# Two transformer layers: attention, quantised feed-forward, mixture of experts

A Trainium2 kernel in raw Bass, and a series of changes to it. Each change is traced through the code, then its result is given.

The kernel runs its phases in the order of `PHASES`, and the residual stream is held in `core.x`, except that the expert outputs are added to its copy in `acc`. In `attention_phase` every engine loops over `B` = 4 batches: PE transposes 8 tiles, projects them and transposes the split operands in `A`, while Scalar and Vector move results between PSUM and SBUF. Pool applies rope in the first attention, forms the residues in `rest` that split queries and keys into three bf16 parts, and fills `Vg` for each group of 4 heads. For each group, PE forms the scores for the maxima, the scores for the exponentials and the weighted sums, Scalar takes the exponentials, and Vector takes the maxima and normalises. Buffers such as `qk`, `A`, `E` and the PSUM banks are reused by parity, and explicit semaphore counts order all accesses.

## The inputs

The reference program's inputs, by name, type and shape:

~~~text
L0_attn_x: float32 [4, 1024, 256]
L0_attn_wq: float32 [256, 256]
L0_attn_wk: float32 [256, 256]
L0_attn_wv: float32 [256, 256]
L0_attn_wo: float32 [256, 256]
L0_ffn_wq_gate: int32 [704, 256]
L0_ffn_s_gate: float32 [704]
L0_ffn_wq_up: int32 [704, 256]
L0_ffn_s_up: float32 [704]
L0_ffn_wq_down: int32 [256, 704]
L0_ffn_s_down: float32 [256]
L1_attn_W_qkv: float32 [256, 768]
L1_attn_W_o: float32 [256, 256]
L1_ffn_w_norm: float32 [256]
L1_ffn_w_router: float32 [256, 32]
L1_ffn_w_gate: float32 [32, 256, 176]
L1_ffn_w_up: float32 [32, 256, 176]
L1_ffn_w_down: float32 [32, 176, 256]
L1_ffn_sw_gate: float32 [256, 704]
L1_ffn_sw_up: float32 [256, 704]
L1_ffn_sw_down: float32 [704, 256]
L1_ffn_w_shared_gate: float32 [256, 1]
~~~

## The kernel

This version passes the check below. Parts that the changes do not touch are left out, as marked.

~~~python
from contextlib import ExitStack
import concourse.bass as bass
from concourse import mybir
import numpy as np
F32 = mybir.dt.float32
BF16 = mybir.dt.bfloat16
I32 = mybir.dt.int32
U32 = mybir.dt.uint32
ALU = mybir.AluOpType
ACT = mybir.ActivationFunctionType
AX = mybir.AxisListType
P = 128
B, T, D = 4, 1024, 256
NTOK = B * T
NT = NTOK // P
TPB = T // P
KC = D // P
NH, HD = 16, 16
FF = 704
FB = -(-FF // P)
NE, TOPK, CAP, EF = 32, 4, 128, 176
EH = EF // 2
CT = 4
NCH = NT // CT
CW = CT * P
TRASH = P
ZERO_POINT = 128.0
LN_EPS, RMS_EPS = 1e-5, 1e-6
NEG = -1e30
VW = 32
ROPE = HD // 2
CONST = {}
# ... lines 33 to 37 left out
NCONST = _at
def hid(j):
    return min(P, FF - j * P)
def constants():
# ... lines 42 to 50 left out
    put("expert", np.tile(np.arange(NE), (P, 1)))
    put("token", p[:, None] + P * np.arange(NT)[None, :])
    put("slot", NTOK + np.tile(p[:, None], (1, NE)))
# ... lines 54 to 59 left out
    put("slopes", np.tile(np.stack(parts + parts, 1).reshape(-1), (P, 1)))
    put("kbase", np.tile(np.repeat(P * (np.arange(TPB) - TPB // 2), 3), (P, 1)))
    put("kpos", np.tile(p[:, None], (1, 3)))
# ... lines 63 to 69 left out
class Core:
    def __init__(self, nc, ctx, dram):
        self.nc, self.dram, self.sems = nc, dram, []
        def sb(name, shape, dt=F32):
            return ctx.enter_context(nc.sbuf_tensor(name, shape, dt))
# ... lines 75 to 89 left out
    def const(self, name):
        lo, hi = CONST[name]
        return self.consts[:, lo:hi]
def scope(core, ctx):
    nc = core.nc
    def sb(name, shape, dt=F32):
        return ctx.enter_context(nc.sbuf_tensor(name, shape, dt))
    def ps(name, shape, dt=F32):
        return ctx.enter_context(nc.psum_tensor(name, shape, dt))
    def sem(name):
        core.sems.append(nc.alloc_semaphore(name=name))
        return core.sems[-1]
    return sb, ps, sem
def prepare_phase(core):
    nc, dram = core.nc, core.dram
    with ExitStack() as ctx:
# ... lines 106 to 138 left out
        with nc.Block() as block:
            @block.sync
            def _(sp):
                sp.dma_start(core.consts[:], dram["consts"]).then_inc(c_in, 16)
                for q, s, a, b in (("L0_ffn_wq_gate", "L0_ffn_s_gate", qg, sg), ("L0_ffn_wq_up", "L0_ffn_s_up", qu, su)):
                    full = (FB - 1) * P
                    sp.dma_start(a[:, 0:FB - 1, :], dram[q][0:full, :].rearrange("(j p) d -> p j d", p=P)).then_inc(q_in, 16)
                    sp.dma_start(a[0:hid(FB - 1), FB - 1, :], dram[q][full:FF, :]).then_inc(q_in, 16)
                sp.dma_start(qd[:], dram["L0_ffn_wq_down"].rearrange("(k p) f -> p k f", p=P)).then_inc(q_in, 16)
                for w, name in enumerate(("L0_attn_wq", "L0_attn_wk", "L0_attn_wv", "L0_attn_wo")):
                    sp.dma_start(wn[:, w], dram[name].rearrange("(m p) d -> p m d", p=P)).then_inc(w_in, 16)
            @block.gpsimd
            def _(pool):
                full = (FB - 1) * P
                for s, b in (("L0_ffn_s_gate", sg), ("L0_ffn_s_up", su)):
                    v = dram[s].rearrange("(f a) -> f a", a=1)
                    pool.dma_start(b[:, 0:FB - 1].rearrange("p (j a) -> p j a", a=1),
                                   v[0:full].rearrange("(j p) a -> p j a", p=P)).then_inc(s_in, 16)
                    pool.dma_start(b[0:hid(FB - 1), FB - 1:FB], v[full:FF]).then_inc(s_in, 16)
                pool.dma_start(sd[:].rearrange("p (k a) -> p k a", a=1),
                               dram["L0_ffn_s_down"].rearrange("(k p a) -> p k a", p=P, a=1)).then_inc(s_in, 16)
            @block.scalar
            def _(act):
                for b in range(B):
                    act.dma_start(core.x[:, b * TPB:(b + 1) * TPB, :],
                                  dram["L0_attn_x"][b].rearrange("(i p) d -> p i d", p=P)).then_inc(x_in, 16)
                for n in range(1, len(jobs) // 4, 2):
                    act.wait_ge(turned, n + 1)
                    for i in range(4):
                        _, rows, cols, dst = jobs[4 * n + i]
                        last = nc.scalar.activation(dst, tp[n % 4][0:cols, i, 0:rows], ACT.Copy)
                    last.then_inc(kept, 1)
# ... lines 171 to 200 left out
            def _(pe):
                pe.wait_ge(c_in, 16)
                for n in range(len(jobs) // 4):
                    if 4 * n < nq:
                        pe.wait_ge(deq, 2 * FB + KC)
                    else:
                        pe.wait_ge(w_in, 16 * 4)
                    if n >= 4:
                        k = n - 4
                        pe.wait_ge(stat if k % 2 == 0 else kept, k // 2 + 1)
                    for i in range(4):
                        src, rows, cols, _ = jobs[4 * n + i]
                        last = nc.tensor.transpose(tp[n % 4][0:cols, i, 0:rows], src, core.const("ident")[0:rows, 0:rows])
                    last.then_inc(turned, 1)
# ... lines 215 to 283 left out
            def _(act):
                nc.scalar.activation(core.rstd[:], core.mv[:, :, 1], ACT.Sqrt, bias=core.eps[:, 0:1]).then_inc(root, 1)
                def keep_xT(c, s):
                    for b in range(2):
                        act.wait_ge(turned, c * CT + 2 * b + 2)
                        nc.scalar.activation(xT[:, s, :, b * 2 * P:(b + 1) * 2 * P], tp[:, b], ACT.Copy).then_inc(xT_ready, 1)
                def silus(c):
                    for j in range(FB):
                        r = hid(j)
                        act.wait_ge(gu_ready, c * FB + j + 1)
                        act.wait_ge(h_ready, c * FB + max(j - 1, 0))
                        nc.scalar.activation(silu[0:r, j % 2, :], gate[0:r, j % 2, :], ACT.Tanh, scale=0.5).then_inc(silu_ready, 1)
                keep_xT(0, 0)
                with act.Fori(0, NCH // 2 - 1) as it:
                    for s in range(2):
                        c = it * 2 + s
                        silus(c)
                        keep_xT(c + 1, 1 - s)
                silus(NCH - 2)
                keep_xT(NCH - 1, 1)
                silus(NCH - 1)
# ... lines 305 to 359 left out
def mixture_dense_phase(core, tag, acc, load):
    nc, dram = core.nc, core.dram
    NR = NE + 1
    with ExitStack() as ctx:
# ... lines 364 to 409 left out
        STEPS = 15
        with nc.Block() as block:
            @block.sync
            def _(sp):
# ... lines 414 to 427 left out
                with sp.Fori(0, NCH) as c:
                    sp.wait_ge(normed, (c + 1) * CT)
                    sp.dma_start(dram["xn"][bass.ds(c * CW, CW), :].rearrange("(i p) d -> p i d", p=P), xn[:]).then_inc(xn_sent, 16)
                    sp.wait_ge(x_done, (c + 1) * CT)
                    sp.dma_start(acc[bass.ds(c * CW, CW), :].rearrange("(i p) d -> p i d", p=P),
                                 core.x[:, bass.ds(c * CT, CT), :]).then_inc(acc_sent, 16)
                sp.wait_ge(xn_sent, 16 * NCH)
                sp.wait_ge(acc_sent, 16 * NCH)
            @block.gpsimd
            def _(pool):
                pool.wait_ge(tables, 48)
                with pool.Fori(0, NCH) as c:
                    pool.wait_ge(dest_ready, c + 1)
                    pool.sem_inc(posted, 1)
                    for i in range(CT):
                        for k in range(TOPK):
                            nc.gpsimd.indirect_dma_start(
                                out=dram["table"], out_offset=bass.IndirectOffsetOnAxis(ap=dest[:, i, k:k + 1], axis=0),
                                in_=entry[:, i, k, :], in_offset=None,
                                bounds_check=NE * CAP - 1, oob_is_err=False).then_inc(placed, 16)
                pool.wait_ge(placed, 16 * NCH * CT * TOPK)
            @block.tensor
            def _(pe):
# ... lines 451 to 547 left out
            def _(dve):
# ... lines 549 to 600 left out
                def link(c, instruction):
                    nonlocal done
                    done += 1
                    instruction.then_inc(route, 1)
                    dve.wait_ge(route, c * STEPS + done)
                def shift_logits(c):
                    dve.wait_ge(logit_s, c + 1)
# ... lines 608 to 670 left out
def experts_phase(core, tag, acc):
    nc, dram = core.nc, core.dram
    with ExitStack() as ctx:
# ... lines 674 to 706 left out
        with nc.Block() as block:
            @block.sync
            def _(sp):
                sp.dma_start(table[:], dram["table"].rearrange("(e s) w -> s e w", e=NE)).then_inc(small_in, 16)
                sp.dma_start(wn[:].rearrange("p (k a) -> p k a", a=1),
                             dram["L1_ffn_w_norm"].rearrange("(k p a) -> p k a", p=P, a=1)).then_inc(small_in, 16)
                def load(e, s):
                    for w, name in enumerate(("L1_ffn_w_gate", "L1_ffn_w_up")):
                        sp.dma_start(wgu[:, s, :, w * EF:(w + 1) * EF],
                                     dram[name][bass.ds(e, 1)].rearrange("a (k p) f -> p (a k) f", p=P)).then_inc(w_slot[s], 16)
                    sp.dma_start(wd[:, s], dram["L1_ffn_w_down"][bass.ds(e, 1)].rearrange("a (h f) d -> f (a h) d", h=2)).then_inc(w_slot[s], 16)
                load(0, 0)
                load(1, 1)
                with sp.Fori(1, NE // 2) as it:
                    for s in range(2):
                        sp.wait_ge(dn_s, it * 2 + s - 1)
                        load(it * 2 + s, s)
            @block.gpsimd
            def _(pool):
                def gather(e, s):
                    pool.wait_ge(gidx_s, e + 1)
                    pool.sem_inc(posted, 1)
                    nc.gpsimd.indirect_dma_start(out=xg[:, s, :], out_offset=None, in_=dram["xn"],
                                                 in_offset=bass.IndirectOffsetOnAxis(ap=gidx[:, s:s + 1], axis=0),
                                                 bounds_check=NTOK + TRASH - 1, oob_is_err=True).then_inc(gathered[s], 16)
                def add(e, s):
                    pool.wait_ge(y_s, e + 1)
                    pool.wait_ge(added, 16 * e)
                    pool.sem_inc(posted, 1)
                    nc.gpsimd.indirect_dma_start(out=acc, out_offset=bass.IndirectOffsetOnAxis(ap=sidx[:, s:s + 1], axis=0),
                                                 in_=ys[:, s, :], in_offset=None, compute_op=ALU.add,
                                                 bounds_check=NTOK + TRASH - 1, oob_is_err=True).then_inc(added, 16)
                gather(0, 0)
                gather(1, 1)
                with pool.Fori(0, NE // 2 - 1) as it:
                    for s in range(2):
                        add(it * 2 + s, s)
                        gather(it * 2 + s + 2, s)
                add(NE - 2, 0)
                add(NE - 1, 1)
                pool.wait_ge(added, 16 * NE)
            @block.tensor
            def _(pe):
# ... lines 750 to 786 left out
            def _(act):
                act.wait_ge(small_in, 32)
                def keep(e, s):
                    act.wait_ge(turned, e + 1)
                    for k in range(KC):
                        last = nc.scalar.activation(xgT[:, s, k, :], tp[:, s, k * P:(k + 1) * P], ACT.Copy, scale=wn[:, k:k + 1])
                    last.then_inc(xgT_s, 1)
                def body(it, e, s, more):
                    act.wait_ge(gu_s, e + 1)
                    nc.scalar.activation(silu[:, s, :], gu[:, s, 0:EF], ACT.Tanh, scale=0.5).then_inc(silu_s, 1)
                    if more:
                        keep(e + 1, 1 - s)
                    act.wait_ge(h_turned, e + 1)
                    nc.scalar.activation(hT[:, s], ht[0:EH, s, 0:2 * P].rearrange("p (h c) -> p h c", h=2), ACT.Copy).then_inc(hT_s, 1)
                keep(0, 0)
                pairs(act, body)
            @block.vector
            def _(dve):
                dve.wait_ge(small_in, 32)
                for e in range(2):
                    nc.vector.tensor_copy(gidx[:, e:e + 1], table[:, e, 0:1]).then_inc(gidx_s, 1)
                def weigh(e, s):
                    dve.wait_ge(dn_s, e + 1)
                    if not (isinstance(e, int) and e < 2):
                        dve.wait_ge(added, 16 * (e - 1))
                    nc.vector.tensor_copy(sidx[:, s:s + 1], at(table, e)[:, 0:1])
                    nc.vector.tensor_scalar(ys[:, s, :], dn[:, s, 0:D], at(table[:].bitcast(F32), e)[:, 1:2], 0.25,
                                            ALU.mult, ALU.mult).then_inc(y_s, 1)
                def body(it, e, s, more):
                    dve.wait_ge(silu_s, e + 1)
                    nc.vector.scalar_tensor_tensor(out=silu2[:, s, :], in0=silu[:, s, :], scalar=1.0, in1=gu[:, s, 0:EF],
                                                   op0=ALU.add, op1=ALU.mult).then_inc(silu2_s, 1)
                    dve.wait_ge(silu2_s, e + 1)
                    nc.vector.tensor_tensor(h[:, s, :], silu2[:, s, :], gu[:, s, EF:2 * EF], ALU.mult).then_inc(h_s, 1)
                    if not (isinstance(e, int) and e >= NE - 2):
                        dve.wait_ge(gathered[s], 16 * (it + 1))
                        nc.vector.tensor_copy(gidx[:, s:s + 1], at(table, e + 2)[:, 0:1]).then_inc(gidx_s, 1)
                    weigh(e, s)
                pairs(dve, body)
# ... lines 826 to 833 left out
            def _(sp):
                for b in range(B):
                    sp.dma_start(core.x[:, b * TPB:(b + 1) * TPB, :],
                                 acc[b * T:(b + 1) * T, :].rearrange("(i p) d -> p i d", p=P)).then_inc(back[b], 16)
            @block.vector
            def _(dve):
                for t in range(NT):
                    if t % TPB == 0:
                        dve.wait_ge(back[t // TPB], 16)
                    last = nc.vector.bn_stats(bn[:, t, :], core.x[:, t, :])
                last.then_inc(stats, 1)
                dve.wait_ge(stats, 1)
                for t in range(NT):
                    nc.vector.bn_aggr(core.mv[:, t, :], bn[:, t, :])
def spread(ap, axis, n):
    u = ap.unsqueeze(axis)
    shape = list(u.shape)
    shape[axis] = n
    return u.to_broadcast(shape)
def attention_phase(core, tag, second):
    nc, dram = core.nc, core.dram
    W = 6 * HD + (6 if second else 0)
    WM = W + 3
    GH = 4
    NG = NH // GH
    HALF = 512
    QH = T // HALF
    KPH = HALF // P
    units = [(h, kt, max(0, kt - KPH * h) * P if second else 0)
             for h in range(QH) for kt in range(KPH * (h + 1) if second else TPB)]
    U = len(units)
# ... lines 865 to 867 left out
    C = len(chunks)
    beside = [C * min(u, U - 2) // (U - 2) for u in range(U + 1)]
    NV = 2
    with ExitStack() as ctx:
# ... lines 872 to 878 left out
        A = sb(tag + "A", [P, 2, 2, NH, W], BF16)
        QT = sb(tag + "QT", [WM, NH, T], BF16)
        KT = sb(tag + "KT", [WM, NH, T], BF16)
        V = sb(tag + "V", [P, TPB, NH, HD])
        Vg = sb(tag + "Vg", [P, TPB, GH, VW])
        E = sb(tag + "E", [P, 2, GH, HALF])
# ... lines 885 to 897 left out
        ident, ident_b = core.const("ident"), core.ident_b
        names = ("w_in ones consts_b root scales normed turned xT_kept qkv qk_kept v_kept roped part1 rested "
                 "part2 parts ops_turned ops_dve ops_act chunk_done reduced v_group m_step m_turned mT_kept m_rows "
                 "scored exps pv y_kept y_turned y_step y_normed out_turned yT_kept out_done x_done stats aggregated")
        S = {n: sem(tag + n) for n in names.split()}
        (w_in, ones, consts_b, root, scales, normed, turned, xT_kept, qkv, qk_kept, v_kept, roped, part1, rested,
         part2, parts, ops_turned, ops_dve, ops_act, chunk_done, reduced, v_group, m_step, m_turned, mT_kept, m_rows,
         scored, exps, pv, y_kept, y_turned, y_step, y_normed, out_turned, yT_kept, out_done, x_done,
         stats, aggregated) = (S[n] for n in names.split())
        def tile_bank(i):
            return bank[:, (i // 2) % 2, :].rearrange("p (k h c) -> p k h c", k=KC, h=2)
        def ops_bank(n):
            return bank[:, 5 + n % 2, :].bitcast(BF16).rearrange("p (h c) -> p h c", h=8)
        def before(b, per_batch, n):
            return b * per_batch + max(n, 0)
        with nc.Block() as block:
            @block.sync
            def _(sp):
                if second:
                    sp.dma_start(core.wqkvT[:], dram["L1_attn_W_qkv"].rearrange("(k p) e -> p k e", p=P)).then_inc(w_in, 16)
                    sp.dma_start(core.woT[:], dram["L1_attn_W_o"].rearrange("(k p) e -> p k e", p=P)).then_inc(w_in, 16)
                def rows(b, g):
                    sp.wait_ge(mT_kept, b * NG + g + 1)
                    for j in range(GH):
                        h = g * GH + j
                        dst = QT[W:WM, h, :].rearrange("r (q c) -> r q c", c=P)
                        sp.dma_start(dst, mT[j * 3 * TPB:(j + 1) * 3 * TPB, :]).then_inc(m_rows, 16)
                with sp.Fori(0, B) as b:
                    for g in range(NG):
                        rows(b, g)
            @block.gpsimd
            def _(pool):
                def rope(b, i):
                    tab = core.const("rope").rearrange("p (i s r) -> p i s r", i=TPB, s=2)
                    z = qk[:, i % 2]
                    pool.wait_ge(qk_kept, b * TPB + i + 1)
                    pool.wait_ge(roped, b * 2 * TPB + 2 * i)
                    H2 = ROPE // 2
                    nc.gpsimd.tensor_tensor(rot[:, 1, :, 0:H2], z[:, :, H2:ROPE], spread(tab[:, i, 1, 0:H2], 1, 2 * NH), ALU.mult)
                    nc.gpsimd.tensor_tensor(rot[:, 1, :, H2:ROPE], z[:, :, 0:H2], spread(tab[:, i, 1, H2:ROPE], 1, 2 * NH), ALU.mult)
                    nc.gpsimd.tensor_tensor(rot[:, 0, :, :], z[:, :, 0:ROPE], spread(tab[:, i, 0, :], 1, 2 * NH),
                                            ALU.mult).then_inc(roped, 1)
                    pool.wait_ge(roped, b * 2 * TPB + 2 * i + 1)
                    nc.gpsimd.tensor_tensor(z[:, :, 0:ROPE], rot[:, 0], rot[:, 1], ALU.add).then_inc(roped, 1)
                def rests(b, i):
                    pool.wait_ge(part1, b * TPB + i + 1)
                    pool.wait_ge(parts, b * TPB + i)
                    for q, slot in ((0, 0), (1, 1)):
                        a = A[:, i % 2, q, :, 0:6 * HD].rearrange("p h (s d) -> p h s d", d=HD)
                        nc.gpsimd.tensor_tensor(rest[:, q], qk[:, i % 2, q * NH:(q + 1) * NH, :], a[:, :, slot, :],
                                                ALU.subtract).then_inc(rested, 1)
                def third_parts(b, i):
                    pool.wait_ge(part2, b * TPB + i + 1)
                    for q, low, slot in ((0, 3, 5), (1, 0, 2)):
                        a = A[:, i % 2, q, :, 0:6 * HD].rearrange("p h (s d) -> p h s d", d=HD)
                        last = nc.gpsimd.tensor_tensor(a[:, :, slot, :], rest[:, q], a[:, :, low, :], ALU.subtract)
                    last.then_inc(parts, 1)
                with pool.Fori(0, B) as b:
                    if not second:
                        rope(b, 0)
                    for i in range(TPB):
                        if not second and i + 1 < TPB:
                            rope(b, i + 1)
                        rests(b, i)
                        third_parts(b, i)
                    for g in range(NG):
                        pool.wait_ge(consts_b, 1)
                        pool.wait_ge(v_kept, (b + 1) * TPB)
                        pool.wait_ge(pv, (b * NG + g) * U)
                        own = V[:, :, g * GH:(g + 1) * GH, :]
                        one = Vg[:, :, :, HD:HD + 1].to_broadcast([P, TPB, GH, HD])
                        nc.gpsimd.tensor_tensor(Vg[:, :, :, 0:HD], own, one, ALU.mult).then_inc(v_group, 1)
            @block.tensor
            def _(pe):
                def max_chunks(G, head, lo, hi):
                    for n in range(lo, min(hi, C)):
                        j, qt, kh, w = chunks[n]
                        pe.wait_ge(reduced, G * C + max(n - 1, 0))
                        out = bank[:, 5 + n % 2, 0:w]
                        q = QT[0:W, head + j, qt * P:(qt + 1) * P]
                        k = KT[0:W, head + j, kh * HALF:kh * HALF + w]
                        diag = second and qt * P < kh * HALF + w <= (qt + 1) * P
                        last = nc.tensor.matmul(out, q, k, start=True, stop=not diag)
                        if diag:
                            last = nc.tensor.matmul(out[:, w - P:w], ident_b[:], masks[:, 0, :], start=False, stop=True)
                        last.then_inc(chunk_done, 1)
                def turn_max(G):
                    pe.wait_ge(m_step, (G + 1) * 4)
                    out = bank[0:GH * 3 * TPB, 5, :].bitcast(BF16)[:, 0:P]
                    nc.tensor.transpose(out, mparts[:].rearrange("p j r q -> p (j r q)"), ident_b[:]).then_inc(m_turned, 1)
                def score_pair(G, head, u, pair):
                    half, kt, c0 = units[u]
                    pe.wait_ge(exps, G * 2 * U + (2 * u - 1 + pair if u else 0))
                    for j in (2 * pair, 2 * pair + 1):
                        out = bank[:, j, c0:HALF]
                        k = KT[:, head + j, kt * P:(kt + 1) * P]
                        q = QT[:, head + j, half * HALF + c0:(half + 1) * HALF]
                        diag = second and kt >= KPH * half
                        last = nc.tensor.matmul(out, k, q, start=True, stop=not diag)
                        if diag:
                            last = nc.tensor.matmul(out[:, 0:P], ident_b[:], masks[:, 1, :], start=False, stop=True)
                    last.then_inc(scored, 1)
                def pv_unit(G, u):
                    half, kt, c0 = units[u]
                    first, final = u == 0 or units[u - 1][0] != half, u == U - 1 or units[u + 1][0] != half
                    pe.wait_ge(exps, G * 2 * U + 2 * u + 2)
                    if first:
                        pe.wait_ge(y_kept, G * NV + half)
                    if u == 0:
                        pe.wait_ge(v_group, G + 1)
                    for j in range(GH):
                        last = nc.tensor.matmul(bank[VW * j:VW * (j + 1), 4, c0:HALF], Vg[:, kt, j, :], E[:, u % 2, j, c0:HALF],
                                                start=first, stop=final, tile_position=(0, VW * j))
                    last.then_inc(pv, 1)
                def turn_y(G, half):
                    pe.wait_ge(y_kept, G * NV + half + 1)
                    pe.wait_ge(y_normed, G * NV + half)
                    for i in range(KPH):
                        last = nc.tensor.transpose(bank[:, 7, i * P:(i + 1) * P], Ysb[:, half, i * P:(i + 1) * P], ident)
                    last.then_inc(y_turned, 1)
                def group(b, g, more):
                    G, head = b * NG + g, g * GH
                    pe.wait_ge(m_rows, (G + 1) * GH * 16)
                    def chunk_run(lo, hi):
                        if more:
# ... lines 1023 to 1037 left out
                    turn_y(G, 1)
                def turn_tile(b, i):
                    pe.wait_ge(normed, b * TPB + i + 1)
                    if i >= 4:
                        pe.wait_ge(xT_kept, b * (TPB // 2) + i // 2 - 1)
                    for k in range(KC):
                        last = nc.tensor.transpose(tile_bank(i)[:, k, i % 2, :], xn[:, i, k * P:(k + 1) * P], ident)
                    last.then_inc(turned, 1)
                def project(b, i):
                    pe.wait_ge(xT_kept, b * (TPB // 2) + i // 2 + 1)
                    pe.wait_ge(qk_kept, before(b, TPB, i - 1))
                    for k in range(KC):
                        nc.tensor.matmul(bank[:, 2 + i % 2, :], xT[:, k, i * P:(i + 1) * P], core.wqkvT[:, k, 0:2 * D],
                                         start=(k == 0), stop=(k == KC - 1))
                    pe.wait_ge(v_kept, before(b, TPB, i))
                    for k in range(KC):
                        last = nc.tensor.matmul(bank[:, 4, 0:D], xT[:, k, i * P:(i + 1) * P], core.wqkvT[:, k, 2 * D:3 * D],
                                                start=(k == 0), stop=(k == KC - 1))
                    last.then_inc(qkv, 1)
                def turn_ops(b, i):
                    pe.wait_ge(parts, b * TPB + i + 1)
                    for n in range(4):
                        pe.wait_ge(ops_dve, b * 3 * TPB + 3 * i + max(n - 1, 0))
# ... lines 1061 to 1065 left out
                def turn_out(b, i):
                    pe.wait_ge(yT_kept, before(b, TPB, i - 1))
                    for k in range(KC):
                        last = nc.tensor.transpose(bank[:, i % 2, k * P:(k + 1) * P], y[:, i, k * P:(k + 1) * P], ident)
                    last.then_inc(out_turned, 1)
                def out_proj(b, i):
                    pe.wait_ge(yT_kept, b * TPB + i + 1)
                    pe.wait_ge(x_done, before(b, TPB, i - 1))
                    for k in range(KC):
                        last = nc.tensor.matmul(bank[:, 2 + i % 2, 0:D], yT[:, i % 2, k, :], core.woT[:, k, :],
                                                start=(k == 0), stop=(k == KC - 1))
                    last.then_inc(out_done, 1)
                pe.wait_ge(consts_b, 3 if second else 1)
                if second:
                    pe.wait_ge(w_in, 32)
                with pe.Fori(0, B) as b:
                    for i in range(4):
                        turn_tile(b, i)
                    project(b, 0)
                    project(b, 1)
                    for i in range(4, TPB):
                        turn_tile(b, i)
                    for i in range(TPB):
                        if i + 2 < TPB:
                            project(b, i + 2)
                        turn_ops(b, i)
                    pe.wait_ge(ops_dve, (b + 1) * 3 * TPB)
                    pe.wait_ge(ops_act, (b + 1) * TPB)
                    max_chunks(b * NG, 0, 0, C)
                    turn_max(b * NG)
                    for g in range(NG):
                        group(b, g, g + 1 < NG)
                    pe.wait_ge(y_normed, (b + 1) * NG * NV)
                    turn_out(b, 0)
                    for i in range(TPB):
                        if i + 1 < TPB:
                            turn_out(b, i + 1)
                        out_proj(b, i)
            @block.scalar
            def _(act):
                nc.scalar.activation(core.rstd[:], core.mv[:, :, 1], ACT.Sqrt, bias=core.eps[:, 0:1]).then_inc(root, 1)
                def take(b, i):
                    act.wait_ge(qkv, b * TPB + i + 1)
                    act.wait_ge(rested, before(b, 2 * TPB, 2 * (i - 1)))
                    nc.scalar.activation(V[:, i, :, :], bank[:, 4, 0:D].rearrange("p (h d) -> p h d", d=HD),
                                         ACT.Copy).then_inc(v_kept, 1)
                    pq = bank[:, 2 + i % 2, :].rearrange("p (h d) -> p h d", d=HD)
                    nc.scalar.activation(qk[:, i % 2, 0:NH, :], pq[:, 0:NH], ACT.Copy, scale=HD ** -0.5)
                    nc.scalar.activation(qk[:, i % 2, NH:2 * NH, :], pq[:, NH:2 * NH], ACT.Copy).then_inc(qk_kept, 1)
                def first_parts(b, i):
                    act.wait_ge(qk_kept if second else roped, b * TPB * (1 if second else 2) + (i + 1) * (1 if second else 2))
                    act.wait_ge(ops_turned, before(b, 4 * TPB, 4 * (i - 1)))
                    for q, slots in ((0, slice(0, 3)), (1, slice(1, 6, 2))):
                        dst = A[:, i % 2, q, :, 0:6 * HD].rearrange("p h (s d) -> p h s d", d=HD)[:, :, slots, :]
                        last = nc.scalar.activation(dst, spread(qk[:, i % 2, q * NH:(q + 1) * NH, :], 2, 3), ACT.Copy)
                    last.then_inc(part1, 1)
                def keep_ops(b, i):
                    act.wait_ge(ops_turned, b * 4 * TPB + 4 * i + 4)
                    nc.scalar.activation(KT[0:W, 8:16, i * P:(i + 1) * P], ops_bank(3)[0:W], ACT.Copy).then_inc(ops_act, 1)
                def exp_unit(G, u):
                    half, kt, c0 = units[u]
                    act.wait_ge(pv, G * U + max(u - 1, 0))
                    for pair in range(2):
                        act.wait_ge(scored, G * 2 * U + 2 * u + pair + 1)
                        nc.scalar.activation(E[:, u % 2, 2 * pair:2 * pair + 2, c0:HALF], bank[:, 2 * pair:2 * pair + 2, c0:HALF],
                                             ACT.Exp).then_inc(exps, 1)
                def keep_y(G, half):
                    done = sum(1 for h, _, _ in units if h <= half)
                    act.wait_ge(pv, G * U + done)
                    act.wait_ge(y_turned, G * NV + half)
                    nc.scalar.activation(Ysb[:, half, :], bank[:, 4, :], ACT.Copy).then_inc(y_kept, 1)
                def group(b, g):
                    for u in range(U):
                        exp_unit(b * NG + g, u)
                        if u and units[u][0] != units[u - 1][0]:
                            keep_y(b * NG + g, 0)
                    keep_y(b * NG + g, 1)
                with act.Fori(0, B) as b:
                    def keep_tiles(k):
                        act.wait_ge(turned, b * TPB + 2 * k + 2)
                        dst = xT[:, :, 2 * k * P:2 * (k + 1) * P].rearrange("p k (h c) -> p k h c", h=2)
                        nc.scalar.activation(dst, tile_bank(2 * k), ACT.Copy).then_inc(xT_kept, 1)
                    keep_tiles(0)
                    keep_tiles(1)
                    take(b, 0)
                    keep_tiles(2)
                    keep_tiles(3)
                    for i in range(TPB + 1):
                        if i + 1 < TPB:
                            take(b, i + 1)
                        if i < TPB:
                            first_parts(b, i)
                        if i:
                            keep_ops(b, i - 1)
                    for g in range(NG):
                        group(b, g)
                    for i in range(TPB):
                        act.wait_ge(out_turned, b * TPB + i + 1)
                        act.wait_ge(out_done, before(b, TPB, i - 1))
                        nc.scalar.activation(yT[:, i % 2], bank[:, i % 2, 0:D].rearrange("p (k c) -> p k c", k=KC),
                                             ACT.Copy).then_inc(yT_kept, 1)
            @block.vector
            def _(dve):
                dve.wait_ge(root, 1)
                nc.vector.reciprocal(core.rstd[:], core.rstd[:]).then_inc(scales, 1)
                nc.vector.memset(KT[96:WM, :, :], 1.0).then_inc(ones, 1)
                nc.vector.memset(Vg[:], 0.0).then_inc(ones, 1)
                dve.wait_ge(ones, 2)
                nc.vector.memset(Vg[:, :, :, HD:HD + 1], 1.0).then_inc(consts_b, 1)
                if second:
                    nc.vector.memset(mx[:], NEG)
                    nc.vector.tensor_copy(masks[:, 0, :], core.const("mask_qk"))
                    nc.vector.tensor_copy(masks[:, 1, :], core.const("mask_kq")).then_inc(consts_b, 1)
                    for s in range(2):
                        nc.vector.tensor_copy(A[:, s, 0, :, 6 * HD:W], core.const("slopes").rearrange("p (h s) -> p h s", h=NH))
                        last = nc.vector.tensor_copy(A[:, s, 1, :, 6 * HD + 3:W], spread(core.const("kpos"), 1, NH))
                    last.then_inc(consts_b, 1)
                dve.wait_ge(scales, 1)
                def second_parts(b, i):
                    if second:
                        nc.vector.tensor_copy(A[:, i % 2, 1, :, 6 * HD:6 * HD + 3],
                                              spread(core.const("kbase")[:, 3 * i:3 * i + 3], 1, NH))
                    for q, slots in ((0, slice(3, 5)), (1, slice(0, 5, 4))):
                        dve.wait_ge(rested, b * 2 * TPB + 2 * i + q + 1)
                        dst = A[:, i % 2, q, :, 0:6 * HD].rearrange("p h (s d) -> p h s d", d=HD)[:, :, slots, :]
                        last = nc.vector.tensor_copy(dst, spread(rest[:, q], 2, 2))
                    last.then_inc(part2, 1)
                def keep_ops(b, i):
                    for n in range(3):
                        dve.wait_ge(ops_turned, b * 4 * TPB + 4 * i + n + 1)
                        dst = (QT if n // 2 == 0 else KT)[0:W, (n % 2) * 8:(n % 2) * 8 + 8, i * P:(i + 1) * P]
                        nc.vector.tensor_copy(dst, ops_bank(n)[0:W]).then_inc(ops_dve, 1)
                def reduce_chunks(G, lo, hi):
                    for n in range(lo, min(hi, C)):
                        j, qt, kh, w = chunks[n]
                        dve.wait_ge(chunk_done, G * C + n + 1)
                        nc.vector.tensor_reduce(mx[:, j, qt, kh:kh + 1], bank[:, 5 + n % 2, 0:w], AX.X, ALU.max).then_inc(reduced, 1)
                def maxima(G):
                    dve.wait_ge(reduced, (G + 1) * C)
                    nc.vector.tensor_reduce(m[:], mx[:], AX.X, ALU.max).then_inc(m_step, 1)
                    dve.wait_ge(m_step, G * 4 + 1)
                    nc.vector.tensor_scalar(mparts[:, :, 0, :], m[:], -1.0, None, ALU.mult).then_inc(m_step, 1)
                    dve.wait_ge(m_step, G * 4 + 2)
                    nc.vector.scalar_tensor_tensor(out=mrest[:], in0=m[:], scalar=-1.0, in1=mparts[:, :, 0, :],
                                                   op0=ALU.mult, op1=ALU.subtract).then_inc(m_step, 1)
                    dve.wait_ge(m_step, G * 4 + 3)
                    nc.vector.tensor_copy(mparts[:, :, 1, :], mrest[:]).then_inc(ones, 1)
                    dve.wait_ge(ones, 2 + G + 1)
                    nc.vector.tensor_tensor(mparts[:, :, 2, :], mrest[:], mparts[:, :, 1, :], ALU.subtract).then_inc(m_step, 1)
                def keep_max(G):
                    dve.wait_ge(m_turned, G + 1)
                    dve.wait_ge(m_rows, G * GH * 16)
                    nc.vector.tensor_copy(mT[:], bank[0:GH * 3 * TPB, 5, :].bitcast(BF16)[:, 0:P]).then_inc(mT_kept, 1)
                def norm_y(G, g, half):
                    z = bank[:, 7, :].rearrange("p (i j v) -> p i j v", i=KPH, j=GH)
                    dve.wait_ge(y_turned, G * NV + half + 1)
                    dve.wait_ge(y_normed, G * NV + half)
                    nc.vector.reciprocal(rden[:], z[:, :, :, HD]).then_inc(y_step, 1)
                    dve.wait_ge(y_step, G * NV + half + 1)
                    dst = y[:, half * KPH:(half + 1) * KPH, bass.ds(g * GH * HD, GH * HD)].rearrange("p i (j d) -> p i j d", d=HD)
                    nc.vector.tensor_tensor(dst, z[:, :, :, 0:HD], spread(rden[:], 3, HD), ALU.mult).then_inc(y_normed, 1)
                def group(b, g, more):
                    G = b * NG + g
                    for u in range(U):
                        if u > 2 and units[u - 2][0] != units[u - 3][0]:
                            norm_y(G, g, 0)
                        if more:
                            if u == U - 2:
                                maxima(G + 1)
                                keep_max(G + 1)
                            reduce_chunks(G + 1, beside[u], beside[u + 1])
                    norm_y(G, g, 1)
                with dve.Fori(0, B) as b:
                    for i in range(TPB):
                        t = b * TPB + i
                        dve.wait_ge(out_turned, b * TPB)
                        nc.vector.tensor_scalar(xn[:, i, :], at(core.x, t), at(core.mv, t)[:, 0:1], col(core.rstd, t),
                                                ALU.subtract, ALU.mult).then_inc(normed, 1)
                    for i in range(TPB + 1):
                        if i:
                            keep_ops(b, i - 1)
                        if i < TPB:
                            second_parts(b, i)
                    reduce_chunks(b * NG, 0, C)
                    maxima(b * NG)
                    keep_max(b * NG)
                    for g in range(NG):
                        group(b, g, g + 1 < NG)
                    for i in range(TPB):
                        t = b * TPB + i
                        dve.wait_ge(out_done, t + 1)
                        nc.vector.tensor_tensor(at(core.x, t), bank[:, 2 + i % 2, 0:D], at(core.x, t), ALU.add).then_inc(x_done, 1)
                    for i in range(TPB):
                        dve.wait_ge(scales, 1)
                        dve.wait_ge(x_done, b * TPB + i + 1)
                        nc.vector.bn_stats(bn8[:, i, :], at(core.x, b * TPB + i)).then_inc(stats, 1)
                    dve.wait_ge(stats, (b + 1) * TPB)
                    nc.vector.memset(carrier[:], 0.0)
# ... lines 1264 to 1266 left out
                    dve.wait_ge(aggregated, b + 1)
                    nc.vector.tensor_copy(core.mv[:, bass.ds(b * TPB, TPB), :], mv8[:])
def at(tensor, t):
    return tensor[:, t] if isinstance(t, int) else tensor[:, bass.ds(t, 1)].rearrange("p a d -> p (a d)")
def col(tensor, t):
    return tensor[:, t:t + 1] if isinstance(t, int) else tensor[:, bass.ds(t, 1)]
OUT_SHAPE = (NTOK + TRASH, D)
def store_phase(core):
# ... lines 1275 to 1280 left out
            def _(sp):
                sp.dma_start(core.dram["out"][0:NTOK, :].rearrange("(t p) d -> p t d", p=P), core.x[:]).then_inc(stored, 16)
                sp.wait_ge(stored, 16)
PHASES = ("prep", "ffn0", "attn0", "ffn0", "moe1", "attn1", "moe2")
def program(nc, dram, phases=PHASES):
    nc.disable_value_cache = True
    with ExitStack() as ctx:
        ctx.enter_context(nc.allow_non_contiguous_dma(reason="per-channel scales, once"))
        core = Core(nc, ctx, dram)
        dram["xn"] = nc.dram_tensor("normalised", (NTOK + TRASH, D), F32, kind="Internal").ap()
        dram["table"] = nc.dram_tensor("table", (NE * CAP, 2), I32, kind="Internal").ap()
        dram["acc"] = nc.dram_tensor("acc", (NTOK + TRASH, D), F32, kind="Internal").ap()
# ... lines 1293 to 1309 left out
_INS = ['L0_attn_x', 'L0_attn_wq', 'L0_attn_wk', 'L0_attn_wv', 'L0_attn_wo', 'L0_ffn_wq_gate', 'L0_ffn_s_gate',
# ... lines 1311 to 1313 left out
def kernel(**inputs):
# ... lines 1315 to 1321 left out
    for name, a in arrays.items():
        dram[name[3:]] = nc.dram_tensor(name, a.shape, mybir.dt.from_np(a.dtype), kind="ExternalInput").ap()
    dram["out"] = nc.dram_tensor("out_0", OUT_SHAPE, F32, kind="ExternalOutput").ap()
# ... lines 1325 to 1328 left out
~~~

## The check

Each version is built for the chip and then run in the instruction-level simulator with its race detector on. The run must end, and the outputs must be finite and agree with the reference within bounds. A version can fail by a data race (a PSUM bank conflict among them), a semaphore race, a deadlock, NaN or inf, wrong values, a read of memory that it has not written, or a refusal by the build. The simulator fills memory that was never written with NaN and refuses most reads of bytes that still belong to an earlier tile.

## Change 1, to the kernel above

~~~diff
--- before.py
+++ after.py
@@ -1216,6 +1216,13 @@
                     dve.wait_ge(m_turned, G + 1)
                     dve.wait_ge(m_rows, G * GH * 16)
                     nc.vector.tensor_copy(mT[:], bank[0:GH * 3 * TPB, 5, :].bitcast(BF16)[:, 0:P]).then_inc(mT_kept, 1)
+                def take_v(G, g):
+                    dve.wait_ge(pv, G * U)
+                    nc.vector.tensor_copy(Vg[:, :, :, 0:HD], V[:, :, bass.ds(g * GH, GH), :]).then_inc(v_group, 1)
+                def keep_y(G, half):
+                    done = sum(1 for h, _, _ in units if h <= half)
+                    dve.wait_ge(pv, G * U + done)
+                    nc.vector.tensor_copy(Ysb[:, half, :], bank[:, 4, :]).then_inc(y_kept, 1)
                 def norm_y(G, g, half):
                     z = bank[:, 7, :].rearrange("p (i j v) -> p i j v", i=KPH, j=GH)
                     dve.wait_ge(y_turned, G * NV + half + 1)
@@ -1226,6 +1233,7 @@
                     nc.vector.tensor_tensor(dst, z[:, :, :, 0:HD], spread(rden[:], 3, HD), ALU.mult).then_inc(y_normed, 1)
                 def group(b, g, more):
                     G = b * NG + g
+                    take_v(G, g)
                     for u in range(U):
                         if u > 2 and units[u - 2][0] != units[u - 3][0]:
                             norm_y(G, g, 0)
~~~

The change defines `take_v` and `keep_y` on the Vector engine and calls `take_v` at the start of each `group`, while the Pool loop that fills `Vg` stays. Two things are to be checked: whether `v_group` at `G + 1` means that `Vg` holds all of group `G`, and whether every pair of writes to `Vg` by the two engines is ordered by a semaphore.

For each group Pool's `nc.gpsimd.tensor_tensor(Vg[:, :, :, 0:HD], own, one, ALU.mult)` and Vector's new `tensor_copy` both end in `.then_inc(v_group, 1)`, so the count rises by two. `pv_unit` waits for `G + 1`. At group 0 either writer alone meets the wait for 1. At group 1 the wait for 2 is already met by group 0, so PE can read `Vg` before anyone has refilled it.

Both writers wait for `pv` at `G * U`, which is 0 at group 0 and holds neither. Vector reaches `take_v` after `keep_max`. Through `turn_max`, `max_chunks` and `turn_ops` that chain leads back to `parts` at 8, Pool's last `third_parts`. Pool's first fill of `Vg` stands after it, and Vector never waits on `v_group`.

The two writes of columns 0 to 15 are unordered, which is a data race. It is met at group 0, before the stale read at group 1. The colliding values are equal, but the stale read at group 1 could harm a chip. Vector's `keep_y` is never called.

Verdict: it fails with a data race.

Result: the version failed with a data race.

~~~text
RaceCondition: Single-core race (core 0)
WRITE(a2_Vg) without proper synchronization with prior op WRITE(a2_Vg) which is Pool instruction #75, but this WRITE is only synchronized with Pool instructions through #74.
Prior Instruction I-2129 :  PL TensorTensor wait:S[a2_pv]>=R[Pool_tmp_2126] out=[dt.float32@a2_Vg_set:[[1024, 128], [32, 32], [1, 16]]] in=[dt.float32@a2_V_set:[[2048, 128], [256, 8], [1, 64]], dt.float32@a2_Vg_set+16:[[1024, 128], [32, 32], [0, 16]]] op=AluOpType.mult  update:S[a2_v_group]++1
Current Instruction I-12037 : DVE TensorCopy wait:S[a2_pv]>=R[DVE_tmp_12034] out=[dt.float32@a2_Vg_set:[[1024, 128], [32, 32], [1, 16]]] in=[dt.float32@a2_V_set:[[2048, 128], [256, 8], [1, 64]]]  update:S[a2_v_group]++1
~~~

## Change 2, to the kernel above

~~~diff
--- before.py
+++ after.py
@@ -964,9 +964,7 @@
                         pool.wait_ge(consts_b, 1)
                         pool.wait_ge(v_kept, (b + 1) * TPB)
                         pool.wait_ge(pv, (b * NG + g) * U)
-                        own = V[:, :, g * GH:(g + 1) * GH, :]
-                        one = Vg[:, :, :, HD:HD + 1].to_broadcast([P, TPB, GH, HD])
-                        nc.gpsimd.tensor_tensor(Vg[:, :, :, 0:HD], own, one, ALU.mult).then_inc(v_group, 1)
+                        nc.gpsimd.tensor_copy(Vg[:, :, :, 0:HD], V[:, :, g * GH:(g + 1) * GH, :]).then_inc(v_group, 1)
             @block.tensor
             def _(pe):
                 def max_chunks(G, head, lo, hi):
~~~

The change replaces Pool's multiply of `V` by the ones column of `Vg` with a `tensor_copy` of `V` into the same columns of `Vg`. Two things are to be checked: whether column `HD` of `Vg` holds 1.0 and the columns past it 0.0 when `pv_unit` reads them, and whether the waits on `v_kept` and `pv` order the copy against the accesses of `V` and `Vg`.

Vector runs `nc.vector.memset(Vg[:], 0.0)`, waits for `ones` at 2, then sets `Vg[:, :, :, HD:HD + 1]` to 1.0 and raises `consts_b`. Pool waits for `consts_b` at 1 before its copy, and PE waits for it before its batch loop. The copy writes columns 0 to 15 only, as the multiply did, so column 16 stays 1.0 and columns 17 to 31 stay 0.0. The multiplier was 1.0, so the stored values are those of `V`.

`V` is complete when `v_kept` reaches `(b + 1) * TPB`, one count for each of the 8 `take` calls. The next batch's `take` follows `keep_y(G, 1)` on Scalar, whose `pv` count includes every unit of the group, and the first unit waited for `v_group`. The copy has therefore read `V` before Scalar overwrites it.

For `Vg`, the copy of group `G` waits for `pv` at `G * U`, so all reads of the previous group are finished. It raises `v_group` once, and `pv_unit` waits for `G + 1` at `u == 0`. Both directions are ordered.

Verdict: it passes the check.

Result: the version passed the check.

## Change 3, to the kernel above

~~~diff
--- before.py
+++ after.py
@@ -1148,9 +1148,9 @@
                     keep_tiles(0)
                     keep_tiles(1)
                     take(b, 0)
-                    keep_tiles(2)
-                    keep_tiles(3)
                     for i in range(TPB + 1):
+                        if i in (1, 3):
+                            keep_tiles(2 + i // 2)
                         if i + 1 < TPB:
                             take(b, i + 1)
                         if i < TPB:
~~~

The change moves `keep_tiles(2)` and `keep_tiles(3)` on the Scalar engine from before the per-tile loop to its iterations 1 and 3. Two things are to be checked: whether `project(b, 4)` and `project(b, 6)` get their counts of `xT_kept` without a circular wait, and whether banks 0 and 1 keep tiles 4 to 7 until the moved calls have read them.

`project(b, 4)` waits for `xT_kept` at 4b + 3 and `project(b, 6)` at 4b + 4, the counts of `keep_tiles(2)` and `keep_tiles(3)`. Those calls wait for `turned` at 8b + 6 and 8b + 8. PE turns tiles 4 to 7 before its per-tile loop, and `turn_tile` asks there for `xT_kept` at 4b + 1 or 4b + 2, given by `keep_tiles(0)` and `keep_tiles(1)`. `project(b, 1)` before them needs `v_kept` from `take(b, 0)`. All three Scalar calls still precede Scalar's loop, so `turned` reaches its full count unaided. Scalar's iterations 0 to 2 need `project` up to tile 3 and `turn_ops` up to tile 1, which PE issues before `project(b, 4)`. No wait is circular.

`tile_bank` puts tiles 4 and 5 in bank 0 and tiles 6 and 7 in bank 1. `project` writes banks 2 to 4, and the operand banks are 5 and 6. The next writer of banks 0 and 1 is `score_pair`, after `pe.wait_ge(ops_act, (b + 1) * TPB)`. Scalar gives the last of those counts in iteration 8, after both moved calls, so they read intact data.

Verdict: it passes the check.

Result: the version passed the check.

## Change 4, on top of change 3

~~~diff
--- before.py
+++ after.py
@@ -931,7 +931,6 @@
                     tab = core.const("rope").rearrange("p (i s r) -> p i s r", i=TPB, s=2)
                     z = qk[:, i % 2]
                     pool.wait_ge(qk_kept, b * TPB + i + 1)
-                    pool.wait_ge(roped, b * 2 * TPB + 2 * i)
                     H2 = ROPE // 2
                     nc.gpsimd.tensor_tensor(rot[:, 1, :, 0:H2], z[:, :, H2:ROPE], spread(tab[:, i, 1, 0:H2], 1, 2 * NH), ALU.mult)
                     nc.gpsimd.tensor_tensor(rot[:, 1, :, H2:ROPE], z[:, :, 0:H2], spread(tab[:, i, 1, H2:ROPE], 1, 2 * NH), ALU.mult)
@@ -941,7 +940,7 @@
                     nc.gpsimd.tensor_tensor(z[:, :, 0:ROPE], rot[:, 0], rot[:, 1], ALU.add).then_inc(roped, 1)
                 def rests(b, i):
                     pool.wait_ge(part1, b * TPB + i + 1)
-                    pool.wait_ge(parts, b * TPB + i)
+                    pool.wait_ge(part2, b * TPB + i)
                     for q, slot in ((0, 0), (1, 1)):
                         a = A[:, i % 2, q, :, 0:6 * HD].rearrange("p h (s d) -> p h s d", d=HD)
                         nc.gpsimd.tensor_tensor(rest[:, q], qk[:, i % 2, q * NH:(q + 1) * NH, :], a[:, :, slot, :],
@@ -964,9 +963,7 @@
                         pool.wait_ge(consts_b, 1)
                         pool.wait_ge(v_kept, (b + 1) * TPB)
                         pool.wait_ge(pv, (b * NG + g) * U)
-                        own = V[:, :, g * GH:(g + 1) * GH, :]
-                        one = Vg[:, :, :, HD:HD + 1].to_broadcast([P, TPB, GH, HD])
-                        nc.gpsimd.tensor_tensor(Vg[:, :, :, 0:HD], own, one, ALU.mult).then_inc(v_group, 1)
+                        nc.gpsimd.tensor_copy(Vg[:, :, :, 0:HD], V[:, :, g * GH:(g + 1) * GH, :]).then_inc(v_group, 1)
             @block.tensor
             def _(pe):
                 def max_chunks(G, head, lo, hi):
@@ -1242,10 +1239,10 @@
                         nc.vector.tensor_scalar(xn[:, i, :], at(core.x, t), at(core.mv, t)[:, 0:1], col(core.rstd, t),
                                                 ALU.subtract, ALU.mult).then_inc(normed, 1)
                     for i in range(TPB + 1):
+                        if i < TPB:
+                            second_parts(b, i)
                         if i:
                             keep_ops(b, i - 1)
-                        if i < TPB:
-                            second_parts(b, i)
                     reduce_chunks(b * NG, 0, C)
                     maxima(b * NG)
                     keep_max(b * NG)
~~~

The change drops the first `roped` wait in `rope`, makes `rests` wait on `part2`, fills `Vg` by `tensor_copy`, and runs `second_parts` ahead of `keep_ops`. Two things are to be checked: whether the `kbase` columns of `A` are written only after `turn_ops(b, i - 2)` has read that half, and whether `rot` is overwritten only after the previous tile's add has read it.

The `kbase` copy opens `second_parts` and has no wait of its own. Vector's last `ops_turned` wait before it is now that of `keep_ops(b, i - 2)`, at `n` = 2, which covers three of the four transposes of that half. The fourth can still be reading keys in `A`. This is a fault, but it stands under `if second:` and the first attention never runs it.

In `rope(b, 0)` three multiplies write `rot`, the third raising `roped` to 1, and the add reads `rot` and raises it to 2. `rope(b, 1)` follows at once on Pool and, ahead of its first multiply, now waits only for `qk_kept` at 2, which comes from `take(b, 1)` and does not depend on that add. Its first multiply writes `rot[:, 1, :, 0:H2]` while Pool has awaited `roped` only at 1.

The write is unordered with the add's read, a data race in the first attention, ahead of `rests` losing its `parts` wait at tile 7. By the Trainium skill's GPSIMD Engine Reference each core finishes its own partitions first, so this pair alone would not harm a chip.

Verdict: it fails with a data race.

Result: the version failed with a data race.

~~~text
RaceCondition: Single-core race (core 0)
WRITE(a2_rot) without proper synchronization with prior op READ(a2_rot) which is Pool instruction #14, but this WRITE is only synchronized with Pool instructions through #13.
Prior Instruction I-1801 :  PL TensorTensor wait:S[a2_roped]>=R[Pool_tmp_1798] out=[dt.float32@a2_qk_set:[[1024, 128], [16, 32], [1, 8]]] in=[dt.float32@a2_rot_set:[[512, 128], [1, 256]], dt.float32@a2_rot_set+256:[[512, 128], [1, 256]]] op=AluOpType.add  update:S[a2_roped]++1
Current Instruction I-1807 :  PL TensorTensor wait:S[a2_qk_kept]>=R[Pool_tmp_1804] out=[dt.float32@a2_rot_set+256:[[512, 128], [8, 32], [1, 4]]] in=[dt.float32@a2_qk_set+516:[[1024, 128], [16, 32], [1, 4]], dt.float32@consts_set+723:[[859, 128], [0, 32], [1, 4]]] op=AluOpType.mult 
~~~
